# A change to a kernel

A Trainium2 kernel in raw Bass. Each change is traced through the code before it is run; then its result is given, and at the end why.

## The inputs

From the reference program:

~~~python
kernel_name = 'mk_early_fusion_embed_d1_tok_img768_r4_368948'
~~~

The reference program's inputs, by name, type and shape:

~~~text
x: float32 [4, 3, 224, 224]
x_txt: int32 [4, 512]
L0_tok_W: float32 [192, 768]
L0_tok_b: float32 [192]
L0_txt_basin_coords: float32 [32000, 64]
L0_txt_proj_w: float32 [192, 64]
L0_txt_norm_w: float32 [192]
L0_attn_time_decay: float32 [192]
L0_attn_time_first: float32 [192]
L0_attn_time_mix_k: float32 [1, 1, 192]
L0_attn_time_mix_v: float32 [1, 1, 192]
L0_attn_time_mix_r: float32 [1, 1, 192]
L0_attn_Wk: float32 [192, 192]
L0_attn_Wv: float32 [192, 192]
L0_attn_Wr: float32 [192, 192]
L0_attn_Wo: float32 [192, 192]
L0_ffn_Wg: float32 [192, 8]
L0_ffn_W1: float32 [8, 192, 384]
L0_ffn_b1: float32 [8, 384]
L0_ffn_W2: float32 [8, 384, 192]
L0_ffn_b2: float32 [8, 192]
~~~

## The kernel

This version passes the check below. Parts that the changes do not touch are left out, as marked.

~~~python
import concourse.bass as bass
from concourse import mybir
from contextlib import ExitStack
B, CH, HW, PATCH = 4, 3, 224, 16
D, PD, BASIN, VOCAB = 192, CH * PATCH * PATCH, 64, 32000
NP_, NT = (HW // PATCH) ** 2, 512
T = NP_ + NT
E, H = 8, 384
DA, DB = 128, D - 128
PAIR = 2
ROUNDS = B // PAIR
KP, KH, MOVE = PD // 128, H // 128, T // 2
# ... lines 13 to 23 stand in the diff
    with ctx:
        def sb(name, shape, dt=fp32):
            return ctx.enter_context(nc.sbuf_tensor(name, shape, dt))
        def sem(name):
            return ctx.enter_context(nc.semaphore(name))
        ident = sb("ident", [128, 128])
        ones = sb("ones", [128, 1])
        eiota = sb("eiota", [128, E])
        tokw_s = sb("tokw_s", [128, KP, D])
        tokb_s = sb("tokb_s", [128, D])
        normw_s = sb("normw_s", [128, D])
        projt_s = sb("projt_s", [BASIN, D])
        chan_s = sb("chan_s", [128, 5, 2])
        unmix = sb("unmix", [128, 5, 2])
# ... lines 38 to 45 stand in the diff
        wgb_s = sb("wgb_s", [DB, E])
        eps_s = sb("eps_s", [128, 2])
        bsq = sb("bsq", [128, 2])
        ids_s = sb("ids_s", [128, B * 4], i32)
        idf = sb("idf", [128, 2, B * 4])
# ... lines 51 to 66 stand in the diff
        x3 = sb("x3", [128, 3, T + 1])
# ... lines 68 to 74 stand in the diff
        dif = sb("dif", [128, 4, T])
        ex = sb("ex", [128, 4, T])
# ... lines 77 to 84 stand in the diff
        na, nb, gatet = xm[:, 0, 0:PAIR, :], xm[0:DB, 1, 0:PAIR, :], xm[0:E, 2, 0:PAIR, :]
        sc = sb("sc", [128, PAIR * NTILE, E])
        m8 = sb("m8", [128, PAIR * NTILE, 8])
# ... lines 88 to 96 stand in the diff
        pool_c, vec_c, idc_ready = sem("pool_c"), sem("vec_c"), sem("idc_ready")
        vec = sem("vec")
        xsq_ready, img_mm, img_sb, img_S = sem("xsq_ready"), sem("img_mm"), sem("img_sb"), sem("img_S")
        a_act, a_vec = sem("a_act"), sem("a_vec")
        rowr_ready, rowt_mm, rowt_ready = sem("rowr_ready"), sem("rowt_mm"), sem("rowt_ready")
        emb_mm, emb_sb, ss_ready, rms_ready = sem("emb_mm"), sem("emb_sb"), sem("ss_ready"), sem("rms_ready")
        var_ready, std_ready, nrm_ready = sem("var_ready"), sem("std_ready"), sem("nrm_ready")
        tr_mm, tr_done = sem("tr_mm"), sem("tr_done")
        z_ready, z_used, xm_ready, kvr_mm, kvr_ready = (sem("z_ready"), sem("z_used"), sem("xm_ready"),
                                                        sem("kvr_mm"), sem("kvr_ready"))
        dif_ready, clip_ready, ex_ready, t2_ready, ys_ready = (sem("dif_ready"), sem("clip_ready"),
                                                               sem("ex_ready"), sem("t2_ready"), sem("ys_ready"))
# ... lines 109 to 116 stand in the diff
        TRG = [(b, t0, t1, TILES[t0][0], sum(TILES[t][1] for t in range(t0, t1)))
               for b in range(PAIR) for t0, t1 in ((0, 4), (4, 6))]
# ... lines 119 to 128 stand in the diff
            for dst, src in ((tokw_s, tokw), (tokb_s, tokb.partition_broadcast(128)),
                             (normw_s, normw.partition_broadcast(128)), (projt_s, projt)):
# ... lines 131 to 138 stand in the diff
                    for kind in (slice(0, 2), slice(2, NTILE)):
# ... lines 140 to 146 stand in the diff
            nc.gpsimd.memset(ones[:], 1.0).then_inc(pool_c, 1)
            nc.gpsimd.memset(ident[:], 0.0).then_inc(pool_c, 1)
            nc.gpsimd.iota(eiota[:], [[1, E]], base=0, channel_multiplier=0,
                           allow_small_or_imprecise_dtypes=True).then_inc(pool_c, 1)
# ... lines 151 to 166 stand in the diff
                    for s in range(2):
                        nc.gpsimd.tensor_scalar(dif[:, s, :], dif[:, s, :], 0.0, -3e38, op0=ALU.min, op1=ALU.max)\
# ... lines 169 to 178 stand in the diff
                for q in range(4):
                    act.wait_ge(img_sb, i * 4 + q + 1)
# ... lines 181 to 188 left out
                nc.scalar.activation(st[:, 8, :], st[:, 7, :], ACT.Ln).then_inc(a_act, 1)
                act.wait_ge(a_vec, i * 4 + 3)
                nc.scalar.activation(st[:, 10, :], st[:, 9, :], ACT.Tanh, scale=0.5).then_inc(a_act, 1)
                for q in range(4):
# ... lines 193 to 199 stand in the diff
                for g in range(2):
                    act.wait_ge(rowt_mm, i * 2 + g + 1)
                    nc.scalar.activation(rowt[:, 4 * g:4 * g + 4, :], bank[2 + g][0:BASIN, :].rearrange(
                        "p (j n) -> p j n", j=4), ACT.Copy).then_inc(rowt_ready, 1)
                for j in range(PAIR * 4):
# ... lines 205 to 211 stand in the diff
                def layer_norm(n, dst):
                    act.wait_ge(var_ready, i * LN + n + 1)
                    nc.scalar.activation(rstd[:], mv[:, :, 1], ACT.Sqrt, bias=eps_s[:, 0:1]).then_inc(std_ready, 1)
                    for g in range(NG):
                        act.wait_ge(tr_mm, (i * LN + n) * NG + g + 1)
                        b, _, _, c0, cn = TRG[g // 2]
# ... lines 218 to 238 left out
                for l in range(3):
                    g = i * 3 + l
                    for s, (src, sign) in enumerate(((2, -1.0), (3, -1.0), (0, 1.0), (1, 1.0))):
                        act.wait_ge(clip_ready, g * 4 + s + 1)
                        nc.scalar.activation(ex[:, EXI[s], :], dif[:, src, :], ACT.Exp, scale=sign).then_inc(ex_ready, 1)
                layer_norm(1, lambda b, part, c0, cn: (na if part == 0 else nb)[:, b, c0:c0 + cn])
                act.wait_ge(gap_ready, i + 1)
                nc.scalar.activation(pr[:, 1, :], pr[:, 0, :], ACT.Exp).then_inc(e2_ready, 1)
                for g in range(len(TRG)):
# ... lines 248 to 263 stand in the diff
            pe.wait_ge(emb_w_in, 16 * 4)
            with pe.Fori(0, ROUNDS) as i:
# ... lines 266 to 291 left out
                def transposes(n):
                    for g in range(NG):
                        b, t0, t1, c0, _ = TRG[g // 2]
                        f0, fn = (0, DA) if g % 2 == 0 else (DA, DB)
                        for t in range(t0, t1):
                            if g % 2 == 0:
# ... lines 298 to 304 stand in the diff
                for n in range(NKVR):
                    m, l, half = n // 6, n // 2 % 3, n % 2
# ... lines 307 to 317 left out
                for n, (b, t, off, p) in enumerate(ALL_T):
                    pe.wait_ge(ys_ready, i * 3 + 3)
                    if n >= 8:
                        pe.wait_ge(o_added, i * NALL + n - 7)
                    dst = bank[n % 8][0:p, 0:D]
                    nc.tensor.matmul(dst, ys[:, b, off:off + p], attwa_s[:, 3, :], start=True, stop=False)
                    nc.tensor.matmul(dst, ys[DB * b:DB * b + DB, 2, off:off + p], attwb_s[DB * b:DB * b + DB, 3, :],
# ... lines 325 to 336 stand in the diff
                    for t in range(t0, t1):
                        off, p = TILES[t]
                        last = nc.tensor.transpose(bank[g][0:E, off - c0:off - c0 + p],
                                                   gate[0:p, b * NTILE + t, :], ident[0:p, 0:p])
# ... lines 341 to 386 stand in the diff
            V.memset(mv[:], 1.0)
            V.memset(eps_s[:, 0:1], LN_EPS)
            V.memset(eps_s[:, 1:2], RMS_EPS).then_inc(vec_c, 1)
            dve.wait_ge(ids_in, 16)
            V.tensor_scalar(idf[:, 0, :], ids_s[:], 0.0, float(VOCAB), op0=ALU.is_lt, op1=ALU.mult).then_inc(vec, 1)
            dve.wait_ge(vec, 1)
            V.tensor_tensor(idf[:, 1, :], ids_s[:], idf[:, 0, :], op=ALU.add).then_inc(vec, 1)
# ... lines 394 to 407 stand in the diff
                def link(ins, alone=False):
                    steps[0] += 1
                    ins.then_inc(vec, 1)
# ... lines 411 to 417 stand in the diff
                for q in range(4):
                    dve.wait_ge(img_mm, i * 4 + q + 1)
                    V.tensor_copy(mx[:, q, :], bank[q % 2][0:NIMG, 0:D + 1]).then_inc(img_sb, 1)
# ... lines 421 to 465 left out
                link(V.tensor_scalar(row(16), row(16), -1.0, 1.0, op0=ALU.mult, op1=ALU.add))
                link(V.tensor_tensor(row(16), row(16), row(19), op=ALU.mult))
                link(V.tensor_tensor(row(18), row(18), row(15), op=ALU.mult))
# ... lines 469 to 477 stand in the diff
                    V.tensor_copy(emb[:, 2 * g:2 * g + 2, :], bank[4 + g][:, 0:2 * D].rearrange(
# ... lines 479 to 481 left out
                link(V.reciprocal(row(22), row(21)))
# ... lines 483 to 498 stand in the diff
                    last.then_inc(var_ready, 1)
# ... lines 500 to 508 stand in the diff
                        n = m * 3 + l
                        dve.wait_ge(z_ready, i * 9 + n + 1)
                        V.scalar_tensor_tensor(xm[:, m, l, :], x3[:, l, 1:T + 1], chan_s[:, 2 + m, l // 2:l // 2 + 1],
                                               zb[:, n % 2, :], op0=ALU.mult, op1=ALU.add).then_inc(xm_ready, 1)
                for l in range(3):
# ... lines 514 to 533 left out
                    link(V.scalar_tensor_tensor(den[:], er, 1.0, den[:], op0=ALU.add, op1=ALU.mult))
                    dve.wait_ge(t2_ready, g + 1)
                    link(V.tensor_tensor(num[:], num[:], nu2[:], op=ALU.add))
# ... lines 537 to 545 stand in the diff
                    for p, t0, t1 in ((NIMG, 0, 2), (128, 2, NTILE)):
                        n0, n1 = b * NTILE + t0, b * NTILE + t1
                        last = V.tensor_copy(sc[0:p, n0:n1, :], bank[7][0:p, E * n0:E * n1].rearrange(
                            "p (n e) -> p n e", e=E))
                link(last, alone=True)
                for n in range(NALL):
                    last = V.max(m8[:, n, :], sc[:, n, :])
                link(last, alone=True)
                for n in range(NALL):
                    last = V.max_index(i8[:, n, :], m8[:, n, :], sc[:, n, :])
# ... lines 556 to 597 stand in the diff
           L0_ffn_Wg, L0_ffn_W1, L0_ffn_b1, L0_ffn_W2, L0_ffn_b2):
    import numpy as np
# ... lines 600 to 606 left out
    w1, w2, wg = np.asarray(L0_ffn_W1), np.asarray(L0_ffn_W2), np.asarray(L0_ffn_Wg)
    data = {
# ... lines 609 to 611 left out
        "ids": np.asarray(x_txt).reshape(B * 4, 128).T,
        "basin": np.asarray(L0_txt_basin_coords),
        "projt": np.asarray(L0_txt_proj_w).T,
# ... lines 615 to 622 stand in the diff
    }
    nc = bacc.Bacc("TRN2", target_bir_lowering=False, num_devices=1)
    arrays, args = {}, []
    for name, shape in _INS:
        a = np.ascontiguousarray(data[name])
        assert a.shape == shape, (name, a.shape)
# ... lines 629 to 634 stand in the diff
~~~

## The check

Each version is built for the chip and then run in the instruction-level simulator with its race detector on. The run must end, and the outputs must be finite and agree with the reference within bounds. A version can fail by a data race, a semaphore race, a deadlock, NaN or inf, wrong values, a read of memory that it has not written, or a refusal by the build. The simulator fills memory that was never written with NaN and refuses most reads of bytes that still belong to an earlier tile.

## Change 1, to the kernel above

~~~diff
--- before.py
+++ after.py
@@ -13,11 +13,14 @@
 TILES = [(0, NP_ // 2), (NP_ // 2, NP_ // 2)] + [(NP_ + 128 * j, 128) for j in range(NT // 128)]
 NTILE = len(TILES)
 NIMG = NP_ // 2
-CHUNKS = [TILES[0:3], TILES[3:6]]
+K = 2
+EXP_TILES = -(-PAIR * T // 128)
+SLOT_TILES = (K * PAIR * T + E * 127) // 128
+SLOTS = SLOT_TILES * ROUNDS * 128
 EPS, LN_EPS, RMS_EPS, MAXNORM = 1e-15, 1e-5, 1e-8, 1.0 - 0.004
 ZMAX = 1.0 - 1e-7
 def build(nc, xp, tokw, tokb, ids, basin, projt, normw, chan, attwa, attwb,
-          w1a, w1b, b1t, w2, b2, wga, wgb, out):
+          w1a, w1b, w2, b2, wga, wgb, out, slot_x, slot_y):
     fp32, i32, u32 = mybir.dt.float32, mybir.dt.int32, mybir.dt.uint32
     ALU, ACT, AX = mybir.AluOpType, mybir.ActivationFunctionType, mybir.AxisListType
     ctx = ExitStack()
@@ -38,8 +41,7 @@
         attwa_s = sb("attwa_s", [128, 4, D])
         attwb_s = sb("attwb_s", [128, 4, D])
         w1a_s = sb("w1a_s", [DA, E, H])
-        w1b_s = sb("w1b_s", [DB, E, H])
-        b1_s = sb("b1_s", [128, E, KH])
+        w1b_s = sb("w1b_s", [DB + 1, E, H])
         w2_s = sb("w2_s", [128, E, KH, D])
         b2_s = sb("b2_s", [E, D])
         wga_s = sb("wga_s", [DA, E])
@@ -51,16 +53,13 @@
         idc = sb("idc", [128, B * 4], u32)
         rows = sb("rows", [128, B * 4, BASIN])
         rowr = sb("rowr", [128, PAIR * 4, BASIN])
-        xp_s = sb("xp_s", [128, KP, PAIR * NP_])
         mx = sb("mx", [NIMG, 4, D + 1])
         st = sb("st", [NIMG, 24, 4])
         ss = sb("ss", [128, PAIR * 4])
         rin = sb("rin", [128, PAIR * 4])
-        scr = sb("scr", [128, D])
-        scra = sb("scra", [128, D])
-        carry, carryp = sb("carry", [1, 1]), sb("carryp", [1, 1])
-        h = sb("h", [128, PAIR * NTILE, D])
-        nrm = sb("nrm", [128, PAIR * NTILE, D])
+        carry, carryp = sb("carry", [1, 1]), sb("carryp", [1, 2])
+        h = sb("h", [128, B * NTILE, D])
+        nrm2 = sb("nrm2", [128, PAIR * NTILE, D])
         bn = sb("bn", [128, PAIR * NTILE, 6])
         mv = sb("mv", [128, PAIR * NTILE, 2])
         rstd = sb("rstd", [128, PAIR * NTILE])
@@ -68,7 +67,9 @@
         xm = sb("xm", [128, 3, 3, T])
         zb = sb("zb", [128, 2, T])
         kvr = sb("kvr", [128, 3, 3, T])
-        xsq = kvr[:].rearrange("p m l t -> p (m l t)")[:, 0:KP * PAIR * NP_].rearrange("p (k c) -> p k c", k=KP)
+        kvrf = kvr[:].rearrange("p m l t -> p (m l t)")
+        NPX = KP * PAIR * NP_
+        xsq, xp_s = (kvrf[:, n * NPX:(n + 1) * NPX].rearrange("p (k c) -> p k c", k=KP) for n in range(2))
         osc = sb("osc", [128, T + 1])
         psc = sb("psc", [128, T + 1])
         qsc = sb("qsc", [128, T + 1])
@@ -77,8 +78,10 @@
         exf = ex[:].rearrange("p s t -> p (s t)")
         emb = exf[:, 0:PAIR * 4 * D].rearrange("p (j d) -> p j d", d=D)
         rowt = exf[0:BASIN, PAIR * 4 * D:PAIR * 4 * (D + 128)].rearrange("p (j n) -> p j n", n=128)
+        nrm = exf[:, 0:PAIR * NTILE * D].rearrange("p (n d) -> p n d", d=D)
         bv = sb("bv", [128, T])
         num = sb("num", [128, T])
+        scr, scra = num[:, 0:D], num[:, D:2 * D]
         nu2 = sb("nu2", [128, T])
         den = sb("den", [128, T])
         ys = kvr[:, 0]
@@ -88,9 +91,37 @@
         i8 = sb("i8", [128, PAIR * NTILE, 8], u32)
         ixf = sb("ixf", [128, PAIR * NTILE, 2])
         pr = sb("pr", [128, 4, PAIR * NTILE])
-        oh = sb("oh", [128, 2, PAIR * NTILE, E])
+        oh = sb("oh", [128, K, E, PAIR * NTILE])
+        ohw = sb("ohw", [128, K, E, PAIR * NTILE])
         gate = sb("gate", [128, PAIR * NTILE, E])
-        hid = dif[:].rearrange("p s t -> p (s t)")[:, 0:2 * KH * 384].rearrange("p (b j n) -> p b j n", b=2, j=KH)
+        vmask = sb("vmask", [128, PAIR * NTILE])
+        before = sb("before", [128, 128])
+        all1 = sb("all1", [128, 128])
+        thr = sb("thr", [128, EXP_TILES])
+        siota = sb("siota", [1, SLOT_TILES])
+        rmask = sb("rmask", [128, E, PAIR * NTILE])
+        cnt = sb("cnt", [128, 4, E, PAIR * NTILE])
+        per_e = sb("per_e", [128, 5, E])
+        over = sb("over", [128, E, EXP_TILES])
+        le = cnt[0:1].rearrange("p a e n -> p (a e n)")[:, 0:SLOT_TILES * E].rearrange("p (s e) -> p s e", e=E)
+        emf = sb("emf", [1, SLOT_TILES])
+        slot0 = sb("slot0", [128, 1])
+        posf = sb("posf", [128, K, PAIR * NTILE])
+        emap = sb("emap", [1, ROUNDS * SLOT_TILES], i32)
+        pos = sb("pos", [128, K * PAIR * NTILE], u32)
+        pos_all = sb("pos_all", [128, ROUNDS, K * PAIR * NTILE], u32)
+        prob_all = sb("prob_all", [128, ROUNDS, K, PAIR * NTILE])
+        posg = sb("posg", [128, ROUNDS, K * PAIR * NTILE], u32)
+        diff = dif[:].rearrange("p s t -> p (s t)")
+        def pair_of(start, width):
+            return [diff[:, start + n * width:start + (n + 1) * width] for n in range(2)]
+        xin, hid, xta, xtb, hidt, yo = (pair_of(a, w) for a, w in
+                                        ((0, D), (384, H), (1152, 128), (1408, 128), (1664, H), (2432, D)))
+        NYG = K * PAIR * NTILE
+        yg = [f[:, 0:NYG * D].rearrange("p (n d) -> p n d", d=D)
+              for f in (xm[:].rearrange("p m l t -> p (m l t)"), kvrf)]
+        NZ = SLOT_TILES * ROUNDS // 4
+        zeros = xm[:].rearrange("p m l t -> p (m l t)")[:, 0:NZ * D]
         bank = [ctx.enter_context(nc.psum_tensor(f"bank{n}", [128, 512], fp32)) for n in range(8)]
         ids_in, emb_w_in, att_w_in, ffn_w_in = sem("ids_in"), sem("emb_w_in"), sem("att_w_in"), sem("ffn_w_in")
         xp_in, rows_in, out_done = sem("xp_in"), sem("rows_in"), sem("out_done")
@@ -109,8 +140,14 @@
         o_mm, o_added = sem("o_mm"), sem("o_added")
         gate_mm, gap_ready, e2_ready, gate_ready = sem("gate_mm"), sem("gap_ready"), sem("e2_ready"), sem("gate_ready")
         gt_mm, gt_ready, bias_mm, bias_added = sem("gt_mm"), sem("gt_ready"), sem("bias_mm"), sem("bias_added")
-        up_mm, hid_ready, down_mm, y_added = sem("up_mm"), sem("hid_ready"), sem("down_mm"), sem("y_added")
-        h_final = sem("h_final")
+        zeros_set, zeros_in, mask_ready, rank_mm = sem("zeros_set"), sem("zeros_in"), sem("mask_ready"), sem("rank_mm")
+        pos_ready, scattered, emap_ready = sem("pos_ready"), sem("scattered"), sem("emap_ready")
+        x_in = [sem("x_in0"), sem("x_in1")]
+        y_out = [sem("y_out0"), sem("y_out1")]
+        xt_mm, xt_ready, up_mm, hid_ready = sem("xt_mm"), sem("xt_ready"), sem("up_mm"), sem("hid_ready")
+        ht_mm, ht_ready, down_mm, yo_ready = sem("ht_mm"), sem("ht_ready"), sem("down_mm"), sem("yo_ready")
+        y_added = sem("y_added")
+        posg_ready, gathered, h_final = sem("posg_ready"), [sem("gathered0"), sem("gathered1")], sem("h_final")
         IMG_T = [(b * NTILE + t, b * NP_ + t * NIMG) for b in range(PAIR) for t in range(2)]
         TXT_T = [b * NTILE + 2 + j for b in range(PAIR) for j in range(4)]
         ALL_T = [(b, t, *TILES[t]) for b in range(PAIR) for t in range(NTILE)]
@@ -119,10 +156,12 @@
         LN = 2
         NG = 2 * len(TRG)
         NKVR = 3 * 3 * 2
-        STEPS = PAIR * len(CHUNKS) * E
+        NSLOT = ROUNDS * SLOT_TILES
         NALL = PAIR * NTILE
-        VEC = 87
+        VEC = 107
         block = ctx.enter_context(nc.Block())
+        def hr(i, g, p):
+            return h[0:p, bass.ds(i * NALL + g, 1), :].rearrange("p o d -> p (o d)")
         @block.sync
         def _(sp):
             sp.dma_start(ids_s[:], ids).then_inc(ids_in, 16)
@@ -131,8 +170,36 @@
                 sp.dma_start(dst[:], src).then_inc(emb_w_in, 16)
             for dst, src in ((chan_s, chan), (attwa_s, attwa), (attwb_s, attwb)):
                 sp.dma_start(dst[:], src).then_inc(att_w_in, 16)
-            for dst, src in ((w1a_s, w1a), (w1b_s, w1b), (b1_s, b1t), (w2_s, w2), (b2_s, b2), (wga_s, wga), (wgb_s, wgb)):
+            for dst, src in ((w1a_s, w1a), (w1b_s, w1b), (w2_s, w2), (b2_s, b2), (wga_s, wga), (wgb_s, wgb)):
                 sp.dma_start(dst[:], src).then_inc(ffn_w_in, 16)
+            sp.wait_ge(zeros_set, 1)
+            for n in range(4):
+                sp.dma_start(slot_x[n * NZ * 128:(n + 1) * NZ * 128, :].rearrange("(p j) d -> p (j d)", p=128),
+                             zeros).then_inc(zeros_in, 16)
+            def load(s, par):
+                sp.dma_start(xin[par], slot_x[bass.ds(s * 128, 128), :]).then_inc(x_in[par], 16)
+            def store(s, par):
+                sp.wait_ge(yo_ready, s + 1)
+                sp.dma_start(slot_y[bass.ds(s * 128, 128), :], yo[par]).then_inc(y_out[par], 16)
+            sp.wait_ge(scattered, 16 * NYG)
+            sp.wait_ge(ys_ready, ROUNDS * 3)
+            load(0, 0)
+            load(1, 1)
+            with sp.Fori(0, SLOT_TILES // 2 - 1) as q:
+                for par in range(2):
+                    s = q * 2 + par
+                    sp.wait_ge(xt_mm, s + 1)
+                    load(s + 2, par)
+                    store(s, par)
+            sp.wait_ge(scattered, 16 * NYG * ROUNDS)
+            with sp.Fori(SLOT_TILES // 2 - 1, NSLOT // 2 - 1) as q:
+                for par in range(2):
+                    s = q * 2 + par
+                    sp.wait_ge(xt_mm, s + 1)
+                    load(s + 2, par)
+                    store(s, par)
+            store(NSLOT - 2, 0)
+            store(NSLOT - 1, 1)
             with sp.Fori(0, ROUNDS) as i:
                 sp.wait_ge(h_final, i + 1)
                 for b in range(PAIR):
@@ -140,7 +207,7 @@
                         t0, p = TILES[kind][0]
                         n = len(TILES[kind])
                         dst = out[bass.ds(i * PAIR + b, 1), t0:t0 + n * p, :].rearrange("o (t p) d -> p (o t) d", p=p)
-                        sp.dma_start(dst, h[0:p, b * NTILE + kind.start:b * NTILE + kind.stop, :]).then_inc(out_done, 16)
+                        sp.dma_start(dst, h[0:p, bass.ds(i * NALL + b * NTILE + kind.start, n), :]).then_inc(out_done, 16)
             sp.wait_ge(out_done, 16 * 2 * PAIR * ROUNDS)
         @block.gpsimd
         def _(pool):
@@ -151,16 +218,30 @@
             pool.wait_ge(pool_c, 3)
             nc.gpsimd.affine_select(out=ident[:], in_=ident[:], compare_op=ALU.not_equal, fill=1.0, base=0,
                                     pattern=[[-1, 128]], channel_multiplier=1).then_inc(pool_c, 1)
+            nc.gpsimd.memset(zeros, 0.0).then_inc(zeros_set, 1)
             pool.wait_ge(idc_ready, 1)
             for j in range(B * 4):
                 nc.gpsimd.indirect_dma_start(
                     out=rows[:, j, :], out_offset=None, in_=basin,
                     in_offset=bass.IndirectOffsetOnAxis(ap=idc[:, j:j + 1], axis=0)).then_inc(rows_in, 16)
+            nc.gpsimd.memset(all1[:], 1.0).then_inc(pool_c, 1)
+            nc.gpsimd.memset(vmask[:], 1.0).then_inc(pool_c, 1)
+            nc.gpsimd.iota(thr[:], [[128, EXP_TILES]], base=0, channel_multiplier=0,
+                           allow_small_or_imprecise_dtypes=True).then_inc(pool_c, 1)
+            nc.gpsimd.iota(siota[:], [[1, SLOT_TILES]], base=0, channel_multiplier=0,
+                           allow_small_or_imprecise_dtypes=True).then_inc(pool_c, 1)
+            pool.wait_ge(pool_c, 8)
+            nc.gpsimd.affine_select(out=before[:], in_=all1[:], compare_op=ALU.is_gt, fill=0.0, base=0,
+                                    pattern=[[1, 128]], channel_multiplier=-1).then_inc(pool_c, 1)
+            for b in range(PAIR):
+                cols = vmask[:, b * NTILE:b * NTILE + 2]
+                nc.gpsimd.affine_select(out=cols, in_=cols, compare_op=ALU.is_gt, fill=0.0, base=NIMG,
+                                        pattern=[[0, 2]], channel_multiplier=-1).then_inc(pool_c, 1)
             with pool.Fori(0, ROUNDS) as i:
                 for l in range(3):
                     g = i * 3 + l
                     pool.wait_ge(dif_ready, g + 1)
-                    nc.gpsimd.tensor_tensor(carryp[:], ones[0:1, :], ones[0:1, :], op=ALU.mult)
+                    nc.gpsimd.tensor_tensor(carryp[:, 0:1], ones[0:1, :], ones[0:1, :], op=ALU.mult)
                     for s in range(2):
                         nc.gpsimd.tensor_scalar(dif[:, 2 + s, :], dif[:, s, :], 3e38, 0.0, op0=ALU.min, op1=ALU.max)\
                             .then_inc(clip_ready, 1)
@@ -169,10 +250,30 @@
                             .then_inc(clip_ready, 1)
                     pool.wait_ge(ex_ready, g * 4 + 4)
                     nc.gpsimd.tensor_tensor(nu2[:], ex[:, 3, :], kvr[:, 1, l, :], op=ALU.mult).then_inc(t2_ready, 1)
+                pool.wait_ge(zeros_in, 16 * 4)
+                pool.wait_ge(pos_ready, i + 1)
+                nc.gpsimd.tensor_tensor(carryp[:, 1:2], ones[0:1, :], ones[0:1, :], op=ALU.mult)
+                for n, (b, t, off, p) in enumerate(ALL_T):
+                    for k in range(K):
+                        c = k * NALL + n
+                        nc.gpsimd.indirect_dma_start(
+                            out=slot_x, out_offset=bass.IndirectOffsetOnAxis(ap=pos[0:p, c:c + 1], axis=0),
+                            in_=nrm2[0:p, n, :], in_offset=None).then_inc(scattered, 16)
+            for i in range(ROUNDS):
+                pool.wait_ge(posg_ready, 1)
+                for par in range(2):
+                    pool.wait_ge(y_out[par], 16 * SLOT_TILES // 2 * (i + 1))
+                for n, (b, t, off, p) in enumerate(ALL_T):
+                    for k in range(K):
+                        c = k * NALL + n
+                        nc.gpsimd.indirect_dma_start(
+                            out=yg[i][0:p, c, :], out_offset=None, in_=slot_y,
+                            in_offset=bass.IndirectOffsetOnAxis(ap=posg[0:p, i, c:c + 1], axis=0))\
+                            .then_inc(gathered[i], 16)
         @block.scalar
         def _(act):
             with act.Fori(0, ROUNDS) as i:
-                act.wait_ge(img_mm, i * 4)
+                act.wait_ge(o_mm, i * NALL + 1)
                 act.dma_start(xp_s[:], xp[:, :, bass.ds(i * PAIR * NP_, PAIR * NP_)]).then_inc(xp_in, 16)
                 act.wait_ge(xp_in, 16 * i + 16)
                 nc.scalar.activation(xsq, xp_s[:], ACT.Square).then_inc(xsq_ready, 1)
@@ -193,7 +294,7 @@
                     act.wait_ge(a_vec, i * 4 + 4)
                     if q:
                         act.wait_ge(img_S, i * 8 + 4 + q)
-                    nc.scalar.activation(scra[0:NIMG, :], h[0:NIMG, IMG_T[q][0], :], ACT.Square,
+                    nc.scalar.activation(scra[0:NIMG, :], hr(i, IMG_T[q][0], NIMG), ACT.Square,
                                          accum_out=st[:, 20, q:q + 1]).then_inc(img_S, 1)
                 act.wait_ge(img_S, i * 8 + 8)
                 nc.scalar.activation(st[:, 21, :], st[:, 20, :], ACT.Sqrt).then_inc(a_act, 1)
@@ -205,7 +306,7 @@
                     act.wait_ge(emb_sb, i * 4 + j // 2 + 1)
                     if j:
                         act.wait_ge(ss_ready, i * PAIR * 4 + j)
-                    nc.scalar.activation(scra[:], emb[:, j, :], ACT.Square,
+                    nc.scalar.activation(scra, emb[:, j, :], ACT.Square,
                                          accum_out=ss[:, j:j + 1]).then_inc(ss_ready, 1)
                 act.wait_ge(ss_ready, (i + 1) * PAIR * 4)
                 nc.scalar.activation(rin[:], ss[:], ACT.Sqrt, scale=1.0 / D, bias=eps_s[:, 1:2]).then_inc(rms_ready, 1)
@@ -248,16 +349,31 @@
                     act.wait_ge(gt_mm, i * len(TRG) + g + 1)
                     b, _, _, c0, cn = TRG[g]
                     nc.scalar.activation(gatet[:, b, c0:c0 + cn], bank[g][0:E, 0:cn], ACT.Copy).then_inc(gt_ready, 1)
-                for s in range(STEPS):
-                    e, tiles = s % E, CHUNKS[s // E % len(CHUNKS)]
-                    cn = sum(p for _, p in tiles)
-                    for j in range(KH):
-                        n = s * KH + j
-                        act.wait_ge(up_mm, i * STEPS * KH + n + 1)
-                        if s >= 2:
-                            act.wait_ge(down_mm, i * STEPS * 3 + (s - 1) * 3)
-                        nc.scalar.activation(hid[:, s % 2, j, 0:cn], bank[n % 4][:, 0:cn], ACT.Gelu,
-                                             bias=b1_s[:, e, j:j + 1]).then_inc(hid_ready, 1)
+            def gelu(s, par, first=False):
+                act.wait_ge(up_mm, s + 1)
+                if not first:
+                    act.wait_ge(ht_mm, s - 1)
+                nc.scalar.activation(hid[par], bank[2 + par][:, 0:H], ACT.Gelu).then_inc(hid_ready, 1)
+            def answer(s, par, first=False):
+                act.wait_ge(down_mm, s + 1)
+                if not first:
+                    act.wait_ge(y_out[par], y_stored(s, par))
+                nc.scalar.activation(yo[par], bank[6 + par][:, 0:D], ACT.Copy).then_inc(yo_ready, 1)
+            def y_stored(s, par):
+                return s * 8 - 8 * par
+            gelu(0, 0, first=True)
+            gelu(1, 1, first=True)
+            answer(0, 0, first=True)
+            gelu(2, 0)
+            answer(1, 1, first=True)
+            with act.Fori(1, NSLOT // 2 - 1) as q:
+                gelu(q * 2 + 1, 1)
+                answer(q * 2, 0)
+                gelu(q * 2 + 2, 0)
+                answer(q * 2 + 1, 1)
+            gelu(NSLOT - 1, 1)
+            answer(NSLOT - 2, 0)
+            answer(NSLOT - 1, 1)
         @block.tensor
         def _(pe):
             pe.wait_ge(pool_c, 4)
@@ -298,7 +414,7 @@
                                 pe.wait_ge(nrm_ready, (i * LN + n) * NALL + b * NTILE + t + 1)
                             off, p = TILES[t]
                             last = nc.tensor.transpose(bank[g][0:fn, off - c0:off - c0 + p],
-                                                       nrm[0:p, b * NTILE + t, f0:f0 + fn], ident[0:p, 0:p])
+                                                       (nrm, nrm2)[n][0:p, b * NTILE + t, f0:f0 + fn], ident[0:p, 0:p])
                         last.then_inc(tr_mm, 1)
                 transposes(0)
                 pe.wait_ge(att_w_in, 16 * 3)
@@ -325,12 +441,17 @@
                                      start=False, stop=True).then_inc(o_mm, 1)
                 transposes(1)
                 pe.wait_ge(tr_done, (i + 1) * LN * NG)
-                pe.wait_ge(ffn_w_in, 16 * 7)
+                pe.wait_ge(ffn_w_in, 16 * 6)
                 for n, (b, t, off, p) in enumerate(ALL_T):
                     dst = bank[7][0:p, E * n:E * n + E]
                     nc.tensor.matmul(dst, na[:, b, off:off + p], wga_s[:], start=True, stop=False)
                     last = nc.tensor.matmul(dst, nb[:, b, off:off + p], wgb_s[:], start=False, stop=True)
                 last.then_inc(gate_mm, 1)
+                pe.wait_ge(mask_ready, i + 1)
+                flat = rmask[:].rearrange("p e n -> p (e n)")
+                nc.tensor.matmul(bank[7][:, 0:E * NALL], before[:], flat, start=True, stop=True)
+                nc.tensor.matmul(bank[7][:, E * NALL:2 * E * NALL], all1[:], flat, start=True, stop=True)\
+                    .then_inc(rank_mm, 1)
                 pe.wait_ge(gate_ready, i + 1)
                 for g in range(len(TRG)):
                     b, t0, t1, c0, _ = TRG[g]
@@ -341,46 +462,68 @@
                     last.then_inc(gt_mm, 1)
                 pe.wait_ge(gt_ready, (i + 1) * len(TRG))
                 for n, (b, t, off, p) in enumerate(ALL_T):
-                    if n >= 4:
-                        pe.wait_ge(bias_added, i * NALL + n - 3)
-                    nc.tensor.matmul(bank[4 + n % 4][0:p, 0:D], gatet[:, b, off:off + p], b2_s[:],
+                    if n >= 3:
+                        pe.wait_ge(bias_added, i * NALL + n - 2)
+                    nc.tensor.matmul(bank[4 + n % 3][0:p, 0:D], gatet[:, b, off:off + p], b2_s[:],
                                      start=True, stop=True).then_inc(bias_mm, 1)
-                pe.wait_ge(bias_added, (i + 1) * NALL)
-                def up(s):
-                    b, c, e = s // (E * 2), s // E % 2, s % E
-                    tiles = CHUNKS[c]
-                    c0, cn = tiles[0][0], sum(p for _, p in tiles)
-                    for j in range(KH):
-                        n = s * KH + j
-                        if n >= 4:
-                            pe.wait_ge(hid_ready, i * STEPS * KH + n - 3)
-                        dst = bank[n % 4][:, 0:cn]
-                        nc.tensor.matmul(dst, w1a_s[:, e, 128 * j:128 * j + 128], na[:, b, c0:c0 + cn],
-                                         start=True, stop=False)
-                        nc.tensor.matmul(dst, w1b_s[:, e, 128 * j:128 * j + 128], nb[:, b, c0:c0 + cn],
-                                         start=False, stop=True).then_inc(up_mm, 1)
-                def down(s):
-                    c, e = s // E % 2, s % E
-                    pe.wait_ge(hid_ready, i * STEPS * KH + s * KH + KH)
-                    c0 = CHUNKS[c][0][0]
-                    for t, (off, p) in enumerate(CHUNKS[c]):
-                        n = s * 3 + t
-                        if n >= 4:
-                            pe.wait_ge(y_added, i * STEPS * 3 + n - 3)
-                        for j in range(KH):
-                            last = nc.tensor.matmul(bank[4 + n % 4][0:p, 0:D], hid[:, s % 2, j, off - c0:off - c0 + p],
-                                                    w2_s[:, e, j, :], start=(j == 0), stop=(j == KH - 1))
-                        last.then_inc(down_mm, 1)
-                for s in range(STEPS):
-                    up(s)
-                    if s:
-                        down(s - 1)
-                down(STEPS - 1)
+            def transpose_x(s, par, first=False):
+                pe.wait_ge(x_in[par], s * 8 + 16 - 8 * par)
+                if not first:
+                    pe.wait_ge(xt_ready, s - 1)
+                nc.tensor.transpose(bank[par][:, 0:128], xin[par][:, 0:DA], ident[:])
+                nc.tensor.transpose(bank[par][0:DB, 128:256], xin[par][:, DA:D], ident[:]).then_inc(xt_mm, 1)
+            def up(s, par, e, first=False):
+                pe.wait_ge(xt_ready, s + 1)
+                if not first:
+                    pe.wait_ge(hid_ready, s - 1)
+                dst = bank[2 + par][:, 0:H]
+                nc.tensor.matmul(dst, xta[par], w1a_s[:, bass.ds(e, 1), :].rearrange("p o n -> p (o n)"),
+                                 start=True, stop=False)
+                nc.tensor.matmul(dst, xtb[par][0:DB + 1, :], w1b_s[:, bass.ds(e, 1), :].rearrange("p o n -> p (o n)"),
+                                 start=False, stop=True).then_inc(up_mm, 1)
+            def transpose_h(s, par, first=False):
+                pe.wait_ge(hid_ready, s + 1)
+                if not first:
+                    pe.wait_ge(ht_ready, s - 1)
+                for j in range(KH):
+                    last = nc.tensor.transpose(bank[4 + par][:, 128 * j:128 * j + 128],
+                                               hid[par][:, 128 * j:128 * j + 128], ident[:])
+                last.then_inc(ht_mm, 1)
+            def down(s, par, e, first=False):
+                pe.wait_ge(ht_ready, s + 1)
+                if not first:
+                    pe.wait_ge(yo_ready, s - 1)
+                for j in range(KH):
+                    last = nc.tensor.matmul(bank[6 + par][:, 0:D], hidt[par][:, 128 * j:128 * j + 128],
+                                            w2_s[:, bass.ds(e, 1), j, :].rearrange("p o n -> p (o n)"),
+                                            start=(j == 0), stop=(j == KH - 1))
+                last.then_inc(down_mm, 1)
+            def expert(s):
+                return pe.value_load(emap[0:1, bass.ds(s, 1)], min_val=0, max_val=E - 1)
+            def slot_tile(s, par, first_down=False, first_x=False, first=False, next_x=True):
+                up(s, par, expert(s), first=first)
+                if next_x:
+                    transpose_x(s + 1, 1 - par, first=first_x)
+                down(s - 1, 1 - par, expert(s - 1), first=first_down)
+                transpose_h(s, par, first=first)
+            pe.wait_ge(emap_ready, ROUNDS)
+            transpose_x(0, 0, first=True)
+            up(0, 0, expert(0), first=True)
+            transpose_x(1, 1, first=True)
+            transpose_h(0, 0, first=True)
+            slot_tile(1, 1, first_down=True, first=True)
+            slot_tile(2, 0, first_down=True)
+            with pe.Fori(1, NSLOT // 2 - 1) as q:
+                slot_tile(q * 2 + 1, 1)
+                slot_tile(q * 2 + 2, 0)
+            slot_tile(NSLOT - 1, 1, next_x=False)
+            down(NSLOT - 1, 1, expert(NSLOT - 1))
         @block.vector
         def _(dve):
             V = nc.vector
             V.memset(x3[:, :, 0:1], 0.0)
-            V.memset(osc[:, 0:1], -1e38)
+            V.memset(slot0[:], 0.0)
+            V.memset(osc[:, 0:1], -1e38).then_inc(o_mm, 1)
             V.memset(psc[:, 0:1], 0.0)
             V.memset(qsc[:, 0:1], 0.0)
             V.memset(sc[:], 0.0)
@@ -394,14 +537,14 @@
             dve.wait_ge(vec, 2)
             V.tensor_scalar(idc[:], idf[:, 1, :], 0.0, float(VOCAB - 1), op0=ALU.max, op1=ALU.min).then_inc(idc_ready, 1)
             dve.wait_ge(emb_w_in, 16 * 4)
-            V.tensor_tensor_reduce(out=scr[:], in0=tokb_s[:], in1=tokb_s[:], scale=1.0, scalar=0.0,
+            V.tensor_tensor_reduce(out=scr, in0=tokb_s[:], in1=tokb_s[:], scale=1.0, scalar=0.0,
                                    op0=ALU.mult, op1=ALU.add, accum_out=bsq[:, 0:1]).then_inc(vec, 1)
             dve.wait_ge(vec, 3)
             V.tensor_scalar_add(bsq[:, 1:2], bsq[:, 0:1], 1.0).then_inc(vec_c, 1)
             dve.wait_ge(att_w_in, 16 * 3)
             V.tensor_scalar(unmix[:], chan_s[:], -1.0, 1.0, op0=ALU.mult, op1=ALU.add).then_inc(vec_c, 1)
             dve.wait_ge(vec_c, 3)
-            dve.wait_ge(pool_c, 4)
+            dve.wait_ge(pool_c, 11)
             PRE = 3
             with dve.Fori(0, ROUNDS) as i:
                 steps = [0]
@@ -411,7 +554,6 @@
                     dve.wait_ge(vec, i * VEC + PRE + steps[0])
                     if alone:
                         V.memset(carry[:], 0.0)
-                dve.wait_ge(out_done, i * 16 * 2 * PAIR)
                 dve.wait_ge(rows_in, 16 * B * 4)
                 V.tensor_copy(rowr[:], rows[:, bass.ds(i * PAIR * 4, PAIR * 4), :]).then_inc(rowr_ready, 1)
                 b_img = tokb_s[0:NIMG, :]
@@ -469,9 +611,9 @@
                 link(V.tensor_tensor(row(18), row(18), row(19), op=ALU.mult))
                 for q in range(4):
                     g = IMG_T[q][0]
-                    link(V.tensor_scalar(h[0:NIMG, g, :], b_img, st[:, 16, q:q + 1], None, op0=ALU.mult))
-                    last = V.scalar_tensor_tensor(h[0:NIMG, g, :], mx[:, q, 0:D], st[:, 18, q:q + 1],
-                                                  h[0:NIMG, g, :], op0=ALU.mult, op1=ALU.add)
+                    link(V.tensor_scalar(hr(i, g, NIMG), b_img, st[:, 16, q:q + 1], None, op0=ALU.mult))
+                    last = V.scalar_tensor_tensor(hr(i, g, NIMG), mx[:, q, 0:D], st[:, 18, q:q + 1],
+                                                  hr(i, g, NIMG), op0=ALU.mult, op1=ALU.add)
                 last.then_inc(a_vec, 1)
                 for g in range(4):
                     dve.wait_ge(emb_mm, i * 4 + g + 1)
@@ -483,16 +625,16 @@
                 link(V.tensor_scalar(row(22), row(22), MAXNORM, 1.0, op0=ALU.mult, op1=ALU.min))
                 for q in range(4):
                     g = IMG_T[q][0]
-                    V.tensor_scalar(h[0:NIMG, g, :], h[0:NIMG, g, :], st[:, 22, q:q + 1], None, op0=ALU.mult)
+                    V.tensor_scalar(hr(i, g, NIMG), hr(i, g, NIMG), st[:, 22, q:q + 1], None, op0=ALU.mult)
                 dve.wait_ge(rms_ready, i + 1)
                 link(V.reciprocal(rin[:], rin[:]))
                 for j, g in enumerate(TXT_T):
-                    last = V.scalar_tensor_tensor(h[:, g, :], emb[:, j, :], rin[:, j:j + 1], normw_s[:],
+                    last = V.scalar_tensor_tensor(hr(i, g, 128), emb[:, j, :], rin[:, j:j + 1], normw_s[:],
                                                   op0=ALU.mult, op1=ALU.mult)
-                link(last)
+                link(last, alone=True)
                 def layer_norm(n):
                     for g, (b, t, off, p) in enumerate(ALL_T):
-                        last = V.bn_stats(bn[0:p, g, :], h[0:p, g, :])
+                        last = V.bn_stats(bn[0:p, g, :], hr(i, g, p))
                     link(last, alone=True)
                     for g, (b, t, off, p) in enumerate(ALL_T):
                         last = V.bn_aggr(mv[0:p, g, :], bn[0:p, g, :])
@@ -500,9 +642,10 @@
                     dve.wait_ge(std_ready, i * LN + n + 1)
                     link(V.reciprocal(rstd[:], rstd[:]))
                     for g, (b, t, off, p) in enumerate(ALL_T):
-                        V.tensor_scalar(nrm[0:p, g, :], h[0:p, g, :], mv[0:p, g, 0:1], rstd[0:p, g:g + 1],
+                        V.tensor_scalar((nrm, nrm2)[n][0:p, g, :], hr(i, g, p), mv[0:p, g, 0:1], rstd[0:p, g:g + 1],
                                         op0=ALU.subtract, op1=ALU.mult).then_inc(nrm_ready, 1)
                 layer_norm(0)
+                dve.wait_ge(zeros_in, 16 * 4)
                 dve.wait_ge(tr_done, (i * LN + 1) * NG)
                 for m in range(3):
                     for l in range(3):
@@ -537,9 +680,10 @@
                     link(V.reciprocal(den[:], den[:]))
                     V.tensor_tensor(ys[:, l, :], num[:], den[:], op=ALU.mult).then_inc(ys_ready, 1)
                 for n, (b, t, off, p) in enumerate(ALL_T):
-                    dve.wait_ge(o_mm, i * NALL + n + 1)
-                    V.tensor_tensor(h[0:p, n, :], bank[n % 8][0:p, 0:D], h[0:p, n, :], op=ALU.add).then_inc(o_added, 1)
+                    dve.wait_ge(o_mm, i * NALL + n + 2)
+                    V.tensor_tensor(hr(i, n, p), bank[n % 8][0:p, 0:D], hr(i, n, p), op=ALU.add).then_inc(o_added, 1)
                 dve.wait_ge(o_added, (i + 1) * NALL)
+                V.memset(carry[:], 0.0)
                 layer_norm(1)
                 dve.wait_ge(gate_mm, i + 1)
                 for b in range(PAIR):
@@ -556,42 +700,106 @@
                 V.tensor_tensor(pr[:, 0, :], m8[:, :, 1], m8[:, :, 0], op=ALU.subtract).then_inc(gap_ready, 1)
                 link(last)
                 link(V.tensor_copy(ixf[:], i8[:, :, 0:2]))
-                both = [128, NALL, E]
-                for s in range(2):
-                    link(V.tensor_tensor(oh[:, s, :, :], ixf[:, :, s:s + 1].to_broadcast(both),
-                                         eiota[:].rearrange("p (o e) -> p o e", o=1).to_broadcast(both), op=ALU.is_equal))
+                both = [128, E, NALL]
+                for s in range(K):
+                    link(V.tensor_tensor(oh[:, s], ixf[:, :, s].rearrange("p (o n) -> p o n", o=1).to_broadcast(both),
+                                         eiota[:].rearrange("p (e o) -> p e o", o=1).to_broadcast(both), op=ALU.is_equal))
                 dve.wait_ge(e2_ready, i + 1)
                 link(V.tensor_scalar_add(pr[:, 2, :], pr[:, 1, :], 1.0))
                 link(V.reciprocal(pr[:, 2, :], pr[:, 2, :]))
                 link(V.tensor_tensor(pr[:, 3, :], pr[:, 1, :], pr[:, 2, :], op=ALU.mult))
-                for s in range(2):
-                    link(V.tensor_tensor(oh[:, s, :, :], oh[:, s, :, :],
-                                         pr[:, 2 + s, :].rearrange("p (n o) -> p n o", o=1).to_broadcast(both), op=ALU.mult))
-                V.tensor_tensor(gate[:], oh[:, 0, :, :], oh[:, 1, :, :], op=ALU.add).then_inc(gate_ready, 1)
+                for s in range(K):
+                    link(V.tensor_tensor(ohw[:, s], oh[:, s],
+                                         pr[:, 2 + s, :].rearrange("p (o n) -> p o n", o=1).to_broadcast(both), op=ALU.mult))
+                V.tensor_tensor(gate[:].rearrange("p n e -> p e n"), ohw[:, 0], ohw[:, 1], op=ALU.add)\
+                    .then_inc(gate_ready, 1)
+                link(V.tensor_tensor(rmask[:], oh[:, 0], oh[:, 1], op=ALU.add))
+                V.tensor_tensor(rmask[:], rmask[:], vmask[:].rearrange("p (o n) -> p o n", o=1).to_broadcast(both),
+                                op=ALU.mult).then_inc(mask_ready, 1)
+                V.tensor_copy(prob_all[:, bass.ds(i, 1)].rearrange("p o k n -> p (o k) n"), pr[:, 2:4, :])
+                dve.wait_ge(rank_mm, i + 1)
+                def flat(ap):
+                    return ap.rearrange("p e n -> p (e n)")
+                total, sums, slot, prod = (cnt[:, n] for n in range(4))
+                link(V.tensor_copy(flat(total), bank[7][:, E * NALL:2 * E * NALL]))
+                link(V.tensor_tensor_scan(flat(sums), ones[:].to_broadcast([128, E * NALL]), flat(total), 0.0,
+                                          op0=ALU.mult, op1=ALU.add))
+                link(V.tensor_tensor(sums, sums, total, op=ALU.subtract))
+                link(V.tensor_reduce(per_e[:, 0, :], total, axis=AX.X, op=ALU.add))
+                over_s = [128, E, EXP_TILES]
+                link(V.tensor_tensor(over[:], per_e[:, 0, :].rearrange("p (e o) -> p e o", o=1).to_broadcast(over_s),
+                                     thr[:].rearrange("p (o j) -> p o j", o=1).to_broadcast(over_s), op=ALU.is_gt))
+                link(V.tensor_reduce(per_e[:, 1, :], over[:], axis=AX.X, op=ALU.add))
+                link(V.tensor_tensor_scan(per_e[:, 2, :], ones[:].to_broadcast([128, E]), per_e[:, 1, :], 0.0,
+                                          op0=ALU.mult, op1=ALU.add))
+                link(V.tensor_tensor(per_e[:, 3, :], per_e[:, 2, :], per_e[:, 1, :], op=ALU.subtract))
+                link(V.scalar_tensor_tensor(per_e[:, 4, :], per_e[:, 3, :], 128.0, sums[:, :, 0],
+                                            op0=ALU.mult, op1=ALU.subtract))
+                link(V.tensor_scalar(per_e[:, 4, :], per_e[:, 4, :], slot0[:], None, op0=ALU.add))
+                link(V.tensor_tensor(flat(slot), flat(sums), bank[7][:, 0:E * NALL], op=ALU.add))
+                link(V.tensor_tensor(slot, slot, per_e[:, 4, :].rearrange("p (e o) -> p e o", o=1).to_broadcast(both),
+                                     op=ALU.add))
+                for k in range(K):
+                    link(V.tensor_tensor(prod, slot, oh[:, k], op=ALU.mult))
+                    link(V.tensor_reduce(posf[:, k, :], prod.rearrange("p e n -> p n e"), axis=AX.X, op=ALU.add))
+                V.tensor_copy(pos[:], posf[:].rearrange("p k n -> p (k n)")).then_inc(pos_ready, 1)
+                V.tensor_copy(pos_all[:, bass.ds(i, 1)].rearrange("p o c -> p (o c)"), posf[:].rearrange("p k n -> p (k n)"))
+                le_s = [1, SLOT_TILES, E]
+                link(V.tensor_tensor(le, per_e[0:1, 2, :].rearrange("p (o e) -> p o e", o=1).to_broadcast(le_s),
+                                     siota[:].rearrange("p (s o) -> p s o", o=1).to_broadcast(le_s), op=ALU.is_le))
+                link(V.tensor_reduce(emf[:], le, axis=AX.X, op=ALU.add))
+                V.tensor_scalar_min(emap[:, bass.ds(i * SLOT_TILES, SLOT_TILES)], emf[:], float(E - 1))\
+                    .then_inc(emap_ready, 1)
+                link(V.tensor_scalar_add(slot0[:], slot0[:], float(SLOT_TILES * 128)))
                 for n, (b, t, off, p) in enumerate(ALL_T):
                     dve.wait_ge(bias_mm, i * NALL + n + 1)
-                    V.tensor_tensor(h[0:p, n, :], bank[4 + n % 4][0:p, 0:D], h[0:p, n, :], op=ALU.add)\
+                    V.tensor_tensor(hr(i, n, p), bank[4 + n % 3][0:p, 0:D], hr(i, n, p), op=ALU.add)\
                         .then_inc(bias_added, 1)
                 dve.wait_ge(bias_added, (i + 1) * NALL)
-                for s in range(STEPS):
-                    b, c, e = s // (E * 2), s // E % 2, s % E
-                    for t, (off, p) in enumerate(CHUNKS[c]):
-                        n = s * 3 + t
-                        g = b * NTILE + 3 * c + t
-                        dve.wait_ge(down_mm, i * STEPS * 3 + n + 1)
-                        if e:
-                            dve.wait_ge(y_added, i * STEPS * 3 + n - 2)
-                        last = V.scalar_tensor_tensor(h[0:p, g, :], bank[4 + n % 4][0:p, 0:D], gate[0:p, g, e:e + 1],
-                                                      h[0:p, g, :], op0=ALU.mult, op1=ALU.add)
-                        last.then_inc(y_added, 1)
-                dve.wait_ge(y_added, (i + 1) * STEPS * 3)
-                V.tensor_copy(scr[0:1, 0:1], h[0:1, 0, 0:1]).then_inc(h_final, 1)
                 assert steps[0] == VEC, steps[0]
+            V.memset(xtb[0][DB:DB + 1, :], 1.0)
+            V.memset(xtb[1][DB:DB + 1, :], 1.0)
+            V.tensor_copy(posg[:], pos_all[:]).then_inc(posg_ready, 1)
+            def x_out(s, par, first=False):
+                dve.wait_ge(xt_mm, s + 1)
+                if not first:
+                    dve.wait_ge(up_mm, s - 1)
+                V.tensor_copy(xta[par], bank[par][:, 0:128])
+                V.tensor_copy(xtb[par][0:DB, :], bank[par][0:DB, 128:256]).then_inc(xt_ready, 1)
+            def h_out(s, par, first=False):
+                dve.wait_ge(ht_mm, s + 1)
+                if not first:
+                    dve.wait_ge(down_mm, s - 1)
+                V.tensor_copy(hidt[par], bank[4 + par][:, 0:H]).then_inc(ht_ready, 1)
+            x_out(0, 0, first=True)
+            x_out(1, 1, first=True)
+            h_out(0, 0, first=True)
+            x_out(2, 0)
+            h_out(1, 1, first=True)
+            with dve.Fori(1, NSLOT // 2 - 1) as q:
+                x_out(q * 2 + 1, 1)
+                h_out(q * 2, 0)
+                x_out(q * 2 + 2, 0)
+                h_out(q * 2 + 1, 1)
+            x_out(NSLOT - 1, 1)
+            h_out(NSLOT - 2, 0)
+            h_out(NSLOT - 1, 1)
+            for i in range(ROUNDS):
+                dve.wait_ge(gathered[i], 16 * NYG)
+                for k in range(K):
+                    if k:
+                        dve.wait_ge(y_added, i * K * NALL + NALL)
+                    for n, (b, t, off, p) in enumerate(ALL_T):
+                        g = i * NALL + n
+                        V.scalar_tensor_tensor(h[0:p, g, :], yg[i][0:p, k * NALL + n, :], prob_all[0:p, i, k, n:n + 1],
+                                               h[0:p, g, :], op0=ALU.mult, op1=ALU.add).then_inc(y_added, 1)
+                dve.wait_ge(y_added, (i + 1) * K * NALL)
+                V.memset(carry[:], 0.0).then_inc(h_final, 1)
 EXI = (0, 1, 2, 3)
 _INS = [("xp", (128, KP, B * NP_)), ("tokw", (128, KP, D)), ("tokb", (D,)), ("ids", (128, B * 4)),
         ("basin", (VOCAB, BASIN)), ("projt", (BASIN, D)), ("normw", (D,)), ("chan", (128, 5, 2)),
-        ("attwa", (128, 4, D)), ("attwb", (128, 4, D)), ("w1a", (DA, E, H)), ("w1b", (DB, E, H)),
-        ("b1t", (128, E, KH)), ("w2", (128, E, KH, D)), ("b2", (E, D)), ("wga", (DA, E)), ("wgb", (DB, E))]
+        ("attwa", (128, 4, D)), ("attwb", (128, 4, D)), ("w1a", (DA, E, H)), ("w1b", (DB + 1, E, H)),
+        ("w2", (128, E, KH, D)), ("b2", (E, D)), ("wga", (DA, E)), ("wgb", (DB, E))]
 def kernel(x, x_txt, L0_tok_W, L0_tok_b, L0_txt_basin_coords, L0_txt_proj_w, L0_txt_norm_w,
            L0_attn_time_decay, L0_attn_time_first, L0_attn_time_mix_k, L0_attn_time_mix_v, L0_attn_time_mix_r,
            L0_attn_Wk, L0_attn_Wv, L0_attn_Wr, L0_attn_Wo,
@@ -615,8 +823,7 @@
         "normw": np.asarray(L0_txt_norm_w),
         "chan": np.stack([np.stack([a[:DA], np.concatenate([a[DA:], a[DA:]])], axis=1) for a in chan], axis=1),
         "attwa": att[:DA], "attwb": np.concatenate([att[DA:], att[DA:]]),
-        "w1a": w1[:, :DA].transpose(1, 0, 2), "w1b": w1[:, DA:].transpose(1, 0, 2),
-        "b1t": np.asarray(L0_ffn_b1).reshape(E, KH, 128).transpose(2, 0, 1),
+        "w1a": w1[:, :DA].transpose(1, 0, 2), "w1b": np.concatenate([w1[:, DA:], np.asarray(L0_ffn_b1)[:, None]], axis=1).transpose(1, 0, 2),
         "w2": w2.reshape(E, KH, 128, D).transpose(2, 0, 1, 3),
         "b2": np.asarray(L0_ffn_b2),
         "wga": wg[:DA], "wgb": wg[DA:],
@@ -629,6 +836,8 @@
         arrays[name] = a
         args.append(nc.dram_tensor(name, a.shape, mybir.dt.from_np(a.dtype), kind="ExternalInput").ap())
     args.append(nc.dram_tensor("out", (B, T, D), mybir.dt.float32, kind="ExternalOutput").ap())
+    for name in ("slot_x", "slot_y"):
+        args.append(nc.dram_tensor(name, (SLOTS, D), mybir.dt.float32, kind="Internal").ap())
     build(nc, *args)
     r = run_bass_kernel_spmd(nc, [arrays], core_ids=[0])
     return r.results[0]["out"]
~~~

### Trace

1. The diff, hunk by hunk.
 - Constants: K, EXP_TILES, SLOT_TILES and SLOTS replace CHUNKS.
 - Buffers: `b1_s` goes and `w1b_s` gains a row. `xp_s` moves into `kvr`, `nrm` into `ex`, `scr`/`scra` into `num`. `h` holds B*NTILE tiles, `nrm2` is new, and routing buffers are added. Slot buffers lie over `dif`; `yg` and `zeros` lie over `xm` and `kvr`.
 - Semaphores: `scattered`, `pos_ready`, `x_in`, `y_out` and others are new.
 - Sync: zero fill of `slot_x`, loads and stores of slots, new output slices of `h`.
 - GpSimd: masks, iotas, scatters in each round, gathers afterwards.
 - ACT: the first wait becomes `o_mm`; `gelu`/`answer` follow the rounds.
 - PE: rank matmuls in bank 7, bias in banks 4 to 6, a slot pipeline.
 - DVE: the `out_done` wait goes; routing arithmetic, pipeline copies and the final sum arrive.
 - Host: biases folded into `w1b`, two Internal DRAM tensors.

2. Sizes. T = 196 + 512 = 708 and PAIR*T = 1416. EXP_TILES = 12. SLOT_TILES = (2832 + 1016)//128 = 30, SLOTS = 7680, NSLOT = 60, NALL = 12, NYG = 24, NZ = 15. Zero fill: 4 × 15 × 128 = 7680 rows, all of `slot_x`. `zeros` needs 2880 of `xm`'s 6372 floats, and a `yg` view 4608. `diff` has 2832 and the last slot buffer ends at 2432 + 384 = 2816. `nrm` needs 2304 of 2832. Both halves of `kvrf` need 4704 of 6372. All views fit.

3. Space growth. `h` gains 9216 bytes per partition, `xp_s` returns 9408, `scr`/`scra` 1536 and `b1_s` 96. The new routing buffers come to about 5.6 KB, so the net growth is below 4 KB. The full total is not formed here, and nothing printed points to an overflow.

4. Does `xp_s` in `kvr` collide with the preceding round? `act.wait_ge(o_mm, i * NALL + 1)` asks for 1 in round 0, supplied by the `osc` memset, and for 13 in round 1: that memset and twelve output matmuls. Those matmuls read `ys = kvr[:, 0]` and come after `ys_ready`, so the earlier uses by DVE and GpSimd precede them. DVE's shifted wait `i * NALL + n + 2` matches the extra count. No collision.

5. Is `nrm` over `emb` and `rowt` safe? The text rows of `h` read `emb`, and `link(last, alone=True)` completes that read before `layer_norm(0)` writes `nrm`. PE reads `nrm` before `tr_mm`, on which ACT's layer_norm(0) waits before any Exp writes `ex`. Closed. `nrm2` is different: its reader now includes DMAs.

6. The scatter. GpSimd issues, in each round, 24 of
 `in_=nrm2[0:p, n, :], in_offset=None).then_inc(scattered, 16)`
 with offsets from `pos[0:p, c:c + 1]`. In round 0 it passes `pool.wait_ge(pos_ready, i + 1)` at 1 and issues them. They finish when `scattered` reaches 16 × 24 = 384. Who waits for 384? On the whole page only SP: `sp.wait_ge(scattered, 16 * NYG)` and later `16 * NYG * ROUNDS`. The name is new, so no unchanged left-out line can use it.

7. The next writer of `nrm2`. DVE in round 1 runs `layer_norm(1)`:
 `V.tensor_scalar((nrm, nrm2)[n][0:p, g, :], ...)`.
 Before it stand waits on `o_mm` up to 25, `o_added` 24, `var_ready` through `link`, and `std_ready` 4. None is incremented by a scatter or by SP after its wait. Could a path run through GpSimd? DVE does wait on `t2_ready` in round 1, from a GpSimd instruction after the scatters in the queue. That shows only that the scatters were issued. The Trainium skill's DMA page says the ordering an author has is the completion semaphore; a later instruction on the issuing queue is not a completion.

8. Could the SP path close it? After 384, SP waits `ys_ready` ≥ 6 and loads `xin`. The loads raise `x_in`, which PE awaits only in `transpose_x`, after `pe.wait_ge(emap_ready, ROUNDS)`. That is later than DVE's round 1 write of `nrm2`. `zeros_in` and `rows_in` are complete earlier and carry nothing about scatters. The removed `dve.wait_ge(out_done, ...)` concerned stores of `h`, and is no substitute. The round 0 DMA reads of `nrm2` and the round 1 DVE writes are therefore unordered.

9. `pos` has the same pattern. Round 1's `V.tensor_copy(pos[:], ...).then_inc(pos_ready, 1)` overwrites the offsets with no wait on `scattered`. `posg` is written once after the rounds, and `pos_all` is sliced per round, so those do not repeat it.

10. The `scattered` count itself. In round 1 GpSimd issues 24 more scatters on the same semaphore without waiting for 384. SP's wait at 384 could then be filled partly by round 1 increments while a round 0 DMA is unfinished. The DMA page warns of this when DMAs in flight share one semaphore. A second weakness, reached after round 1's `nrm2` write.

11. Slot pipeline: can it lock? Slot 2: `transpose_x(2)` needs `x_in[0]` ≥ 32, supplied by load(2) after `xt_mm` 1. store(0) needs `yo_ready` 1, from `down(0)` inside slot_tile(1), after transpose_x(2). Load 2 precedes store 0 on SP, so no cycle. A middle trip, s = 30: `x_in[0]` ≥ 256 is 16 loads of even slots. Last: slot 59 has `next_x=False`, and `down(59)` follows. `y_stored(3, 1)` = 16, one store of parity 1. The pipeline runs.

12. PSUM in the routing: the rank matmuls fill columns 0:96 and 96:192 of bank 7 after `mask_ready`, which follows DVE's copy of the gate logits. Bias uses banks 4 to 6 with `n - 2`, so bank 7 is free for DVE's rank reads. No conflict.

13. Values: each position is the base per expert plus a prefix and rank, padded rows are masked by `vmask`, and zero-filled slots keep the reads of `slot_x` defined. `emap` is capped at 7. Nothing wrong appears.

14. Forecast. The first fault should be a data race: round 0's scatter DMAs read `nrm2` (and `pos`) while DVE rewrites them in round 1, with no wait on `scattered` between. The shared count of step 10 ranks second. A checker that flags only accesses overlapping in time could miss both, since attention of round 1 lies between; this is the main doubt.

Verdict before the run: it fails with a data race (chance of passing: 22 in 100).

### Result

The version failed with a data race.

~~~text
RaceCondition: Single-core race (core 0)
WRITE(nrm2) without proper synchronization with prior op READ(nrm2) that updates scattered to 16, but this WRITE only waited on scattered >= 0. The prior op is SDMA packets on SWDGE queue 0 (qPoolDynamic) engines 0,1,2,3,4,5,6,7,8,9,10,11,12,13 (#16 on engine 0).
Prior Instruction I-364 :  PL DMACopy out=[dt.float32@slot_x_set:[[192, 7680], [1, 192]]] in=[dt.float32@nrm2_set:[[2304, 98], [1, 192]], dt.uint32@pos_set:[[24, 98], [1, 1]], R[Pool_last_index_362]] queue=qPoolDynamic mode=Copy oob_is_err=True cce_op=AluOpType.bypass single_packet=False ant_dge_precooked=False  update:S[scattered]+=16
Current Instruction I-2673 : DVE TensorScalarPtr wait:S[vec]>=R[DVE_tmp_2670] out=[dt.float32@nrm2_set:[[2304, 98], [1, 192]]] in=[dt.float32@h_set:R[DVE_tmp_2179][[4608, 98], [1, 192]], dt.float32@mv_set:[[24, 98], [1, 1]], dt.float32@rstd_set:[[12, 98], [1, 1]]] op0=AluOpType.subtract reverse0=False op1=AluOpType.mult reverse1=False apply_transpose=False is_tensor_scalar_addr=False is_scalar_tensor_tensor=False is_tensor_tensor_scan=False negate_second_output=False  update:S[nrm_ready]++1
~~~

## Trying a fix

Steps 6 to 8 found it. I-364 is a scatter reading `nrm2` and raising `scattered` by 16; I-2673 is DVE's `layer_norm(1)` write, whose history holds only `scattered >= 0`. Before that write, round 1 must wait for 384, which also covers `pos` and step 10's shared count.

~~~diff
--- before.py
+++ after.py
@@ -684,4 +684,5 @@
                     V.tensor_tensor(hr(i, n, p), bank[n % 8][0:p, 0:D], hr(i, n, p), op=ALU.add).then_inc(o_added, 1)
                 dve.wait_ge(o_added, (i + 1) * NALL)
+                dve.wait_ge(scattered, i * 16 * NYG)
                 V.memset(carry[:], 0.0)
                 layer_norm(1)
~~~

Round 0 waits for 0 and round 1 for 384, all 24 scatters of round 0, before either `nrm2` or `pos` is rewritten. Round 1's scatters follow `pos_ready` 2, hence this wait, so SP's count of 384 is sound too. GpSimd can finish round 0 without round 1, so no cycle arises; `VEC` is unchanged. The main risk is a hidden fault in the slot pipeline or final gathers. Chance of passing: 82 in 100.

The patched version passed the check.

The pass confirms that the wait for 384 removes the reported race, and the check found no second fault behind it; the patched version was not run on a chip. It cures the fault. It gives up the overlap of round 0's scatters with round 1's `layer_norm(1)` statistics. A wait directly before the `nrm2` writes, inside `layer_norm(n)` for `n` = 1, would keep that overlap. The cover for `pos` and the shared count was not tested alone.

## Why change 1 failed

The deciding rule is the Trainium skill's DMA page: the ordering an author has is the completion semaphore. A semaphore raised by a later GpSimd compute instruction, with no wait for the DMA and no explicit drain on GpSimd between, is no substitute. In the kernel before the change, `nrm` was read by PE transposes and no DMA, so PE's own signals covered every read.

On a chip the accesses are equally unordered, and a late scatter could send round 1's rows into round 0's slots. Round 1's attention lies between, so how often that would happen is not run.

The trace in hindsight. Steps 6 to 8 decided it. Step 7 names one wait wrongly: DVE does not wait on "`var_ready` through `link`". DVE increments it with `last.then_inc(var_ready, 1)`, ACT waits on it, and `link` waits on `vec`. The conclusion is untouched.

Step 5 rests partly on left-out lines, since ACT's call of `layer_norm(0)` is not printed. Step 13 asserts more than it works out.

The result settles step 14's doubt: the checker reports the missing order. The unordered `pos` overwrite of step 9 and the mixing of two rounds in the shared count of step 10 are both absent from the patched version. The wait for 384 precedes round 1's `pos` write and `pos_ready` 2, hence round 1's scatters. Their increments are therefore ordered after the ones that SP's wait for 384 counts, which makes that wait safe as well.

To carry over. When a change makes a DMA in a loop read an on-chip buffer, check that the rewrite in a later trip is ordered after that read, for instance by a wait for the full count of that DMA's completion semaphore on the rewriting engine, or on another engine whose later signal the rewriting engine awaits; for a DMA issued by GpSimd, a semaphore from a later GpSimd compute instruction, with no wait for the DMA and no explicit drain on GpSimd between, shows only that the DMA was issued.
